# Differential attention and gated channel-mix layer with two layer norms

A Trainium2 kernel in raw Bass, and a series of changes to it. Each change is traced through the code, then its result is given.

The kernel projects Q and K, splits each into three bfloat16 parts, and walks 16 groups of four sub-heads, each group in 36 row-maximum units (`max_unit`) and ten score quads. TensorE computes the units into the two PSUM banks of `mx` and VectorE reduces them; `combine` forms the negated maxima, `turn_maxima` transposes them, and `copy_maxima` moves them to `max_rows`, from which SyncE's `place_maxima` puts them into extra rows of `qe`. TensorE then scores a group through `ex`, ScalarE takes the exponential into the five slots of `e_buf`, GpSimd masks the diagonals, and TensorE sums against the values into `acc`. The units of later groups are interleaved with the quads of the current one, and counting semaphores such as `maxed`, `negmax_done`, `negmax_turned`, `negmax_copied`, `scored` and `exped` order the engines. A tail on all engines normalises the attention, projects it, applies a layer norm, the gated channel mix and a second layer norm, and stores the result.

## The inputs

The reference program's inputs, by name, type and shape:

~~~text
L0_attn_x: float32 [2, 1024, 128]
L0_attn_Wq: float32 [128, 128]
L0_attn_Wk: float32 [128, 128]
L0_attn_Wv: float32 [128, 128]
L0_attn_Wo: float32 [128, 128]
L0_attn_lq1: float32 [4]
L0_attn_lk1: float32 [4]
L0_attn_lq2: float32 [4]
L0_attn_lk2: float32 [4]
L0_attn_rms_w: float32 [8]
L0_ffn_W_r: float32 [128, 128]
L0_ffn_W_k: float32 [128, 128]
L0_ffn_W_v: float32 [128, 128]
L0_ffn_mu_r: float32 [128]
L0_ffn_mu_k: float32 [128]
~~~

## The kernel

This version passes the check below.

~~~python
import math
from contextlib import ExitStack
import concourse.bass as bass
from concourse import mybir
F32 = mybir.dt.float32
BF16 = mybir.dt.bfloat16
ALU = mybir.AluOpType
ACT = mybir.ActivationFunctionType
AX = mybir.AxisListType
P = 128
BANK = 512
HEADS = 16
D = P // HEADS // 2
VW = 2 * D
SUBS = 4
STRIP = 32
LAMBDA_INIT = 0.8 - 0.6 * math.exp(-0.3 * 12)
RMS_EPS = 1e-5
LN_EPS = 1e-5
NEG = -1e30
TERMS = [(0, 0), (0, 1), (1, 0), (1, 1), (0, 2), (2, 0)]
KROWS = len(TERMS) * D
XROWS = KROWS + 2
MAX_UNITS = [
    ([(0, 0, 0, 1), (128, 2, 0, 3)], [0, 384]),
    ([(0, 4, 4, 1), (128, 6, 4, 3)], [0, 384]),
    ([(0, 3, 0, 4)], [384]),
    ([(0, 7, 4, 4)], [384]),
    ([(0, 4, 0, 4)], []),
    ([(0, 5, 0, 4)], []),
    ([(0, 6, 0, 4)], []),
    ([(0, 7, 0, 4)], []),
    ([(0, 1, 0, 2), (256, 5, 4, 2)], [128, 384]),
]
NU = len(MAX_UNITS) * SUBS
RING = NU + 1
QUADS = [
    (0, [(0, 0, 512)]),
    (0, [(1, 0, 384), (3, 384, 128)]),
    (0, [(2, 0, 256)]),
    (1, [(0, 0, 512)]),
    (1, [(1, 0, 512)]),
    (1, [(2, 0, 512)]),
    (1, [(3, 0, 512)]),
    (1, [(4, 0, 512)]),
    (1, [(5, 0, 384), (7, 384, 128)]),
    (1, [(6, 0, 256)]),
]
NQ = len(QUADS)
ESLOTS = 5
DIAG = [[col for kb, col, w in parts if kb // 4 == c] for c, parts in QUADS]
NSEL = sum(map(len, DIAG))
SEL_BY = [sum(map(len, DIAG[: k + 1])) for k in range(NQ)]
EARLY = 10
TQUAD = 7
UNITS_AT = [4, 4, 2, 4, 4, 4, 4, 4, 4, 2]
assert sum(UNITS_AT[:TQUAD]) == NU - EARLY and sum(UNITS_AT[TQUAD:]) == EARLY
def wait(eng, sem, value):
    if isinstance(value, int) and value <= 0:
        return
    eng.wait_ge(sem, value)
def build(nc, x, Wq, Wk, Wv, Wo, lq1, lk1, lq2, lk2, rms_w, W_r, W_k, W_v, mu_r, mu_k, out):
    B, S, _ = x.shape
    NB = S // P
    NT = B * NB
    NCH = NT * P // BANK
    GPB = 2 * HEADS // SUBS
    NG = B * GPB
    NSUB = NG * SUBS
    SCALE = D ** -0.5
    q_rows = nc.dram_tensor("q_rows", (NSUB, STRIP, S), BF16, kind="Internal").ap()
    k_rows = nc.dram_tensor("k_rows", (NSUB, STRIP, S), BF16, kind="Internal").ap()
    w_bounce = nc.dram_tensor("w_bounce", (HEADS, VW), F32, kind="Internal").ap()
    q_group = q_rows.rearrange("(n j) r t -> n (j r) t", j=SUBS)
    k_group = k_rows.rearrange("(n j) r t -> n (j r) t", j=SUBS)
    x_tiles = x.rearrange("b (n p) c -> p (b n) c", p=P)
    out_tiles = out.rearrange("b (n p) c -> p (b n) c", p=P)
    with ExitStack() as ctx:
        def sb(name, shape, dt=F32):
            return ctx.enter_context(nc.sbuf_tensor(name, shape, dt))
        def sem(name):
            return ctx.enter_context(nc.semaphore(name))
        x_tok = sb("x_tok", [P, NT, P])
        xT = sb("xT", [P, NT * P])
        wq_sb, wk_sb, wv_sb, wo_sb = (sb(n, [P, P]) for n in ("wq_sb", "wk_sb", "wv_sb", "wo_sb"))
        wf_sb = sb("wf_sb", [P, 3, P])
        wo_scaled = sb("wo_scaled", [P, P])
        w_cur = sb("w_cur", [P, 2, P])
        w_prev = sb("w_prev", [P, 2, P])
        wvT = sb("wvT", [P, P])
        mu = sb("mu", [P, 2])
        mu1 = sb("mu1", [P, 2])
        rms_col = sb("rms_col", [P, 1])
        rms_scaled = sb("rms_scaled", [P, 1])
        lam_in = sb("lam_in", [P, 4, D])
        lam_prod = sb("lam_prod", [P, 2, D])
        lam_sum = sb("lam_sum", [P, 2])
        lam_exp = sb("lam_exp", [P, 2])
        lam_neg = sb("lam_neg", [P, 1])
        identf = sb("identf", [P, P])
        identb = sb("identb", [P, P], BF16)
        ones_rows = sb("ones_rows", [P, S], BF16)
        mask_zero = sb("mask_zero", [P, 2, P], BF16)
        mask = sb("mask", [P, 2, P], BF16)
        parts = [[sb(f"part_{w}{a}", [P, B, S], BF16) for a in range(3)] for w in "qk"]
        rest = sb("rest", [P, 4, BANK])
        v_all = sb("v_all", [P, NG * NB * 2 * VW])
        v_grp = [sb(f"v_grp{i}", [P, NB, 2, STRIP]) for i in range(2)]
        qm = [sb(f"qm{i}", [P, S], BF16) for i in range(2)]
        km = [sb(f"km{i}", [P, S], BF16) for i in range(2)]
        qe = [sb(f"qe{i}", [P, S], BF16) for i in range(2)]
        ke = [sb(f"ke{i}", [P, S], BF16) for i in range(2)]
        part_max = sb("part_max", [P, SUBS, len(MAX_UNITS), 4])
        far_max = sb("far_max", [P, SUBS, 4])
        row_max = sb("row_max", [P, SUBS, NB])
        neg_max = sb("neg_max", [P, 2, SUBS, NB], BF16)
        max_rows = sb("max_rows", [2 * SUBS, S], BF16)
        e_buf = sb("e_buf", [P, ESLOTS, SUBS, BANK])
        o_rows = [sb(f"o_rows{c}", [P, BANK]) for c in range(2)]
        o_tok = sb("o_tok", [P, NG * NB * SUBS * (VW + 1)])
        ex = [ctx.enter_context(nc.psum_tensor(f"ex{i}", [P, 2, BANK], F32)) for i in range(2)]
        acc = [ctx.enter_context(nc.psum_tensor(f"acc{i}", [P, BANK], F32)) for i in range(2)]
        mx = [ctx.enter_context(nc.psum_tensor(f"mx{i}", [P, BANK], F32)) for i in range(2)]
        wide = [ex[0][:, 0, :], ex[0][:, 1, :], ex[1][:, 0, :], ex[1][:, 1, :]]
        narrow = [acc[0][:], acc[1][:], mx[0][:], mx[1][:]]
        names = """x_in wqk_in wv_in w_in small_in bounce_in
                   ident ones_set mask_set vpad_set xcol_set
                   xt_done xt_copied_a xt_copied_d proj_done hi_done rest_done mid_done lo_done
                   v_done v_copied wt_done wvt_copied wt_scaled lam_dots lam_exped lam_done rms_done
                   rows_b0 rows_b1 qkm_in0 qkm_in1 qke_in0 qke_in1 max_rows_in v_grp_set
                   max_scored maxed combined negmax_done negmax_turned negmax_copied
                   scored exped masked summed acc_copied acc_turned o_stored
                   normed_d attn_ready a_turned a_copied a_projected y_added stats1 x1_ready
                   x1_turned x1_copied k_scored r_scored k_relued r_gated k_squared o_scored z_steps z_ready
                   stats2 rms_rooted rooted1 rooted2 half_set quad_seen out_ready out_stored tail_d""".split()
        s = {n: sem(n) for n in names}
        s_qkm = [s["qkm_in0"], s["qkm_in1"]]
        s_qke = [s["qke_in0"], s["qke_in1"]]
        flat = e_buf[:].rearrange("p s j t -> p (s j t)")
        def reuse(lo, n, pattern, **sizes):
            return flat[:, lo:lo + n].rearrange(pattern, **sizes)
        NM = NG * NB
        o_scaled = reuse(0, NM * SUBS * VW, "p (m j w) -> p m j w", j=SUBS, w=VW)
        attn = reuse(4096, NM * 2 * VW, "p (m h w) -> p m h w", h=2, w=VW)
        attn_sq = reuse(6144, NM * 2 * VW, "p (m h w) -> p m h w", h=2, w=VW)
        attn_n = reuse(8192, NM * 2 * VW, "p (b q g h w) -> p b g q h w", b=B, q=NB, g=GPB, h=2)
        z0 = reuse(0, NT * P, "p (c t) -> p c t", c=NCH)
        z = reuse(2048, NT * P, "p (t c) -> p t c", t=NT)
        res = reuse(4096, NT * P, "p (t c) -> p t c", t=NT)
        y = xT[:].rearrange("p (t c) -> p t c", t=NT)
        r_den = sb("r_den", [P, NM, SUBS])
        ssum = sb("ssum", [P, NM * 2])
        rstd = sb("rstd", [P, NM * 2])
        attnT = sb("attnT", [P, NCH, BANK])
        st1 = sb("st1", [P, NT, 6])
        mv1 = sb("mv1", [P, NT, 2])
        ve1 = sb("ve1", [P, NT])
        rs1 = sb("rs1", [P, NT])
        x1 = sb("x1", [P, NT, P])
        x1T = sb("x1T", [P, B, 1 + S])
        k_relu = sb("k_relu", [P, NCH, BANK])
        k_act = sb("k_act", [P, NCH, BANK])
        r_gate = v_all[:].rearrange("p (c t) -> p c t", c=NCH)
        st2 = sb("st2", [P, NT, 6])
        mv2 = sb("mv2", [P, NT, 2])
        ve2 = sb("ve2", [P, NT])
        rs2 = sb("rs2", [P, NT])
        minus_half = sb("minus_half", [P, NM * 2])
        block = ctx.enter_context(nc.Block())
        def load_max_rows(sp, n, par):
            wait(sp, s["max_scored"], NU * (n - 1))
            sp.dma_start(qm[par][:], q_group[n]).then_inc(s_qkm[par], 16)
            sp.dma_start(km[par][:], k_group[n]).then_inc(s_qkm[par], 16)
        def load_exp_rows(sp, n, par):
            wait(sp, s["scored"], 2 * NQ * (n - 1))
            sp.dma_start(qe[par][:], q_group[n]).then_inc(s_qke[par], 16)
            sp.dma_start(ke[par][:], k_group[n]).then_inc(s_qke[par], 16)
        def place_maxima(sp, n, par, visit):
            wait(sp, s_qke[par], 32 * (visit + 1))
            wait(sp, s["negmax_copied"], n + 1)
            for e in range(2):
                sp.dma_start(qe[par][KROWS + e:P:STRIP, :], max_rows[SUBS * e:SUBS * (e + 1), :])\
                    .then_inc(s["max_rows_in"], 16)
        @block.sync
        def _(sp):
            sp.dma_start(x_tok[:], x_tiles).then_inc(s["x_in"], 16)
            sp.dma_start(wq_sb[:], Wq).then_inc(s["wqk_in"], 16)
            sp.dma_start(wk_sb[:], Wk).then_inc(s["wqk_in"], 16)
            sp.dma_start(wv_sb[:], Wv).then_inc(s["wv_in"], 16)
            sp.wait_ge(s["ones_set"], 1)
            for b, done in enumerate((s["rows_b0"], s["rows_b1"])):
                subs = slice(b * NSUB // B, (b + 1) * NSUB // B)
                for rows in (q_rows, k_rows):
                    for h in range(2):
                        lo = subs.start + h * P // 8
                        sp.dma_start(rows[lo:lo + P // 8, KROWS:STRIP, :], ones_rows[:]).then_inc(done, 16)
                for part, need in ((0, "hi_done"), (1, "mid_done"), (2, "lo_done")):
                    sp.wait_ge(s[need], 4 * (b + 1))
                    for w, rows in enumerate((q_rows, k_rows)):
                        for t, term in enumerate(TERMS):
                            if term[w] == part:
                                sp.dma_start(rows[subs, D * t:D * (t + 1), :], parts[w][part][:, b, :])\
                                    .then_inc(done, 16)
                if b == 0:
                    sp.wait_ge(done, 16 * (4 + 2 * len(TERMS)))
                    load_max_rows(sp, 0, 0)
                    load_max_rows(sp, 1, 1)
                    load_exp_rows(sp, 0, 0)
            place_maxima(sp, 0, 0, 0)
            def group(n, par, visit):
                if not isinstance(n, int) or n + 2 < NG:
                    load_max_rows(sp, n + 2, par)
                if not isinstance(n, int) or n + 1 < NG:
                    load_exp_rows(sp, n + 1, 1 - par)
                    place_maxima(sp, n + 1, 1 - par, visit + par)
            group(0, 0, 0)
            group(1, 1, 0)
            sp.wait_ge(s["rows_b1"], 16 * (4 + 2 * len(TERMS)))
            with sp.Fori(1, NG // 2 - 1) as i:
                group(2 * i, 0, i)
                group(2 * i + 1, 1, i)
            group(NG - 2, 0, NG // 2 - 1)
            group(NG - 1, 1, NG // 2 - 1)
            for c in range(NCH):
                sp.wait_ge(s["out_ready"], c + 1)
                sp.dma_start(out_tiles[:, 4 * c:4 * c + 4, :], res[:, 4 * c:4 * c + 4, :])\
                    .then_inc(s["out_stored"], 16)
            sp.wait_ge(s["out_stored"], 16 * NCH)
        v_view = v_all[:].rearrange("p (n k h w) -> p n k h w", n=NG, k=NB, h=2)
        @block.gpsimd
        def _(pool):
            pool.memset(identf[:], 0.0).then_inc(s["ident"], 1)
            pool.memset(identb[:], 0.0).then_inc(s["ident"], 1)
            pool.memset(mask_zero[:], 0.0).then_inc(s["ident"], 1)
            pool.memset(ones_rows[:], 1.0).then_inc(s["ones_set"], 1)
            pool.wait_ge(s["ident"], 3)
            for m in (identf, identb):
                pool.affine_select(out=m[:], in_=m[:], compare_op=ALU.not_equal, fill=1.0, base=0,
                                   pattern=[[-1, P]], channel_multiplier=1).then_inc(s["ident"], 1)
            pool.affine_select(out=mask[:], in_=mask_zero[:], compare_op=ALU.is_ge, fill=NEG, base=0,
                               pattern=[[0, 2], [-1, P]], channel_multiplier=1).then_inc(s["mask_set"], 1)
            for i in range(2):
                pool.memset(v_grp[i][:], 0.0).then_inc(s["vpad_set"], 1)
            pool.wait_ge(s["vpad_set"], 2)
            for i in range(2):
                pool.memset(v_grp[i][:, :, :, VW:VW + 1], 1.0).then_inc(s["vpad_set"], 1)
            pool.memset(x1T[:, :, 0:1], 0.0).then_inc(s["xcol_set"], 1)
            pool.memset(minus_half[:], -0.5).then_inc(s["half_set"], 1)
            pool.wait_ge(s["half_set"], 1)
            pool.wait_ge(s["vpad_set"], 4)
            def stage_values(n, par):
                wait(pool, s["summed"], NQ * (n - 1))
                pool.tensor_copy(v_grp[par][:, :, :, 0:VW], v_view[:, n]).then_inc(s["v_grp_set"], 1)
            pool.wait_ge(s["v_copied"], NCH)
            stage_values(0, 0)
            def group(n, par):
                for k in range(NQ):
                    if DIAG[k]:
                        pool.wait_ge(s["exped"], 2 * NQ * n + 2 * k + 2).then_inc(s["quad_seen"], 1)
                    for col in DIAG[k]:
                        e = e_buf[:, k % ESLOTS, :, col:col + P]
                        pool.affine_select(out=e, in_=e, compare_op=ALU.is_ge, fill=0.0, base=0,
                                           pattern=[[0, SUBS], [1, P]], channel_multiplier=-1)\
                            .then_inc(s["masked"], 1)
                    if k == 2 and not (isinstance(n, int) and n + 1 >= NG):
                        stage_values(n + 1, 1 - par)
            group(0, 0)
            group(1, 1)
            with pool.Fori(1, NG // 2 - 1) as i:
                group(2 * i, 0)
                group(2 * i + 1, 1)
            group(NG - 2, 0)
            group(NG - 1, 1)
            pool.wait_ge(s["tail_d"], 7)
            pool.tensor_tensor(rstd[:], ssum[:], minus_half[:], ALU.pow).then_inc(s["rms_rooted"], 1)
            for ve, rs, stats, rooted in ((ve1, rs1, s["stats1"], s["rooted1"]), (ve2, rs2, s["stats2"], s["rooted2"])):
                for ch in range(NCH):
                    pool.wait_ge(stats, 9 * ch + 9)
                    tiles = slice(4 * ch, 4 * ch + 4)
                    pool.tensor_tensor(rs[:, tiles], ve[:, tiles], minus_half[:, tiles], ALU.pow).then_inc(rooted, 1)
        @block.tensor
        def _(pe):
            def max_unit(n, par, k):
                matmuls, diags = MAX_UNITS[k // SUBS]
                j = k % SUBS
                bank = mx[(par + k) % 2]
                if k == 0:
                    wait(pe, s_qkm[par], 32 * (n // 2 + 1) if isinstance(n, int) else 16 * (n - par) + 32)
                if k == 1:
                    wait(pe, s["negmax_copied"], n)
                else:
                    wait(pe, s["maxed"], NU * n + (k - 1 if k >= 2 else 0))
                for i, col in enumerate(diags):
                    pe.matmul(bank[:, col:col + P], identb[:], mask[:, 0, :], start=i == 0, stop=False,
                              skip_group_check=True)
                rows = slice(STRIP * j, STRIP * j + KROWS)
                for i, (col, qb, kb, nk) in enumerate(matmuls):
                    last = pe.matmul(bank[:, col:col + P * nk], qm[par][rows, P * qb:P * (qb + 1)],
                                     km[par][rows, P * kb:P * (kb + nk)], start=not diags and i == 0,
                                     stop=i == len(matmuls) - 1, skip_group_check=True)
                last.then_inc(s["max_scored"], 1)
            def turn_maxima(n, par):
                pe.wait_ge(s["negmax_done"], n + 1)
                turned = mx[(par + NU) % 2][:].bitcast(BF16)
                for qb in range(NB):
                    last = pe.transpose(turned[0:2 * SUBS, P * qb:P * (qb + 1)],
                                        neg_max[:].rearrange("p e j q -> p q (e j)")[:, qb, :], identb[:])
                last.then_inc(s["negmax_turned"], 1)
            def score_pair(n, par, k, p):
                if k == 0 and p == 0:
                    wait(pe, s_qke[par], 32 * (n // 2 + 1) if isinstance(n, int) else 16 * (n - par) + 32)
                    pe.wait_ge(s["max_rows_in"], 32 * n + 32)
                wait(pe, s["exped"], 2 * NQ * n + 2 * (k - 1) + p + 1)
                c, blocks = QUADS[k]
                for jj in range(2):
                    j = 2 * p + jj
                    rows = slice(STRIP * j, STRIP * j + XROWS)
                    for kb, col, w in blocks:
                        q1 = BANK * (c + 1)
                        last = pe.matmul(ex[p][:, jj, col:col + w], ke[par][rows, P * kb:P * (kb + 1)],
                                         qe[par][rows, q1 - w:q1], start=True, stop=True)
                last.then_inc(s["scored"], 1)
            def sum_quad(n, par, k):
                c, blocks = QUADS[k]
                if k == 0:
                    pe.wait_ge(s["v_grp_set"], n + 1)
                if k in (0, 3):
                    wait(pe, s["o_stored"], 2 * n + c - 1)
                pe.wait_ge(s["exped"], 2 * NQ * n + 2 * k + 2)
                if DIAG[k]:
                    pe.wait_ge(s["masked"], NSEL * n + SEL_BY[k])
                for kb, col, w in blocks:
                    for j in range(SUBS):
                        last = pe.matmul(acc[c][STRIP * j:STRIP * (j + 1), BANK - w:BANK],
                                         v_grp[par][:, kb, j // 2, :],
                                         e_buf[:, k % ESLOTS, j, col:col + w],
                                         start=k in (0, 3), stop=k in (2, NQ - 1), skip_group_check=True)
                last.then_inc(s["summed"], 1)
            def turn_sums(n, c):
                pe.wait_ge(s["acc_copied"], 2 * n + c + 1)
                for qb in range(4):
                    last = pe.transpose(acc[c][:, P * qb:P * (qb + 1)], o_rows[c][:, P * qb:P * (qb + 1)],
                                        identf[:])
                last.then_inc(s["acc_turned"], 1)
            pe.wait_ge(s["ident"], 5)
            pe.wait_ge(s["x_in"], 16)
            for t in range(NT):
                last = pe.transpose(wide[t // 4][:, P * (t % 4):P * (t % 4 + 1)], x_tok[:, t, :], identf[:])
                if t % 4 == 3:
                    last.then_inc(s["xt_done"], 1)
            pe.wait_ge(s["wqk_in"], 32)
            for ch in range(NCH):
                if ch % 2 == 0:
                    pe.wait_ge(s["xt_copied_a"], ch // 2 + 1)
                else:
                    pe.wait_ge(s["xt_copied_d"], ch // 2 + 1)
                for w, weights in enumerate((wq_sb, wk_sb)):
                    m = 2 * ch + w
                    wait(pe, s["rest_done"], m - 3)
                    pe.matmul(narrow[m % 4], weights[:], xT[:, BANK * ch:BANK * (ch + 1)], start=True,
                              stop=True).then_inc(s["proj_done"], 1)
            pe.wait_ge(s["wv_in"], 16)
            for t in range(NT):
                last = pe.matmul(wide[t // 4][:, P * (t % 4):P * (t % 4 + 1)], xT[:, P * t:P * (t + 1)],
                                 wv_sb[:], start=True, stop=True)
                if t % 4 == 3:
                    last.then_inc(s["v_done"], 1)
            pe.wait_ge(s["w_in"], 16 * 4)
            pe.wait_ge(s["v_copied"], NCH)
            for i in range(3):
                last = pe.transpose(wide[0][:, P * i:P * (i + 1)], wf_sb[:, i, :], identf[:])
            last.then_inc(s["wt_done"], 1)
            pe.wait_ge(s["mask_set"], 1)
            pe.wait_ge(s["rest_done"], 2 * NCH)
            for k in range(NU):
                max_unit(0, 0, k)
            turn_maxima(0, 0)
            for k in range(EARLY):
                max_unit(1, 1, k)
            pe.wait_ge(s["wvt_copied"], 1)
            pe.wait_ge(s["wt_scaled"], 4)
            def group(n, par):
                static = isinstance(n, int)
                for k in range(NQ):
                    if k < TQUAD:
                        units = [] if static and n + 1 >= NG else \
                            [(n + 1, 1 - par, EARLY + sum(UNITS_AT[:k]) + u) for u in range(UNITS_AT[k])]
                    else:
                        units = [] if static and n + 2 >= NG else \
                            [(n + 2, par, sum(UNITS_AT[TQUAD:k]) + u) for u in range(UNITS_AT[k])]
                    turn = k == TQUAD and not (static and n + 1 >= NG)
                    before = 0 if turn else len(units) - 1
                    for u in units[:min(before, 1)]:
                        max_unit(*u)
                    score_pair(n, par, k, 0)
                    for u in units[1:min(before, 2)]:
                        max_unit(*u)
                    score_pair(n, par, k, 1)
                    for u in units[2:before]:
                        max_unit(*u)
                    if k == 0:
                        if not (static and n == 0):
                            sum_quad(n - 1, 1 - par, NQ - 1)
                    else:
                        sum_quad(n, par, k - 1)
                    if k == 1 and not (static and n == 0):
                        turn_sums(n - 1, 1)
                    if k == 4:
                        turn_sums(n, 0)
                    if turn:
                        turn_maxima(n + 1, 1 - par)
                    for u in units[before:]:
                        max_unit(*u)
            group(0, 0)
            group(1, 1)
            with pe.Fori(1, NG // 2 - 1) as i:
                group(2 * i, 0)
                group(2 * i + 1, 1)
            group(NG - 2, 0)
            group(NG - 1, 1)
            sum_quad(NG - 1, 1, NQ - 1)
            turn_sums(NG - 1, 1)
            attn_tiles = reuse(8192, NT * P, "p (t e) -> p t e", t=NT)
            pe.wait_ge(s["attn_ready"], 1)
            for ch in range(NCH):
                for i in range(4):
                    t = 4 * ch + i
                    last = pe.transpose(wide[ch][:, P * i:P * (i + 1)], attn_tiles[:, t, :],
                                        identf[:])
                last.then_inc(s["a_turned"], 1)
            pe.wait_ge(s["rms_done"], 2)
            for ch in range(NCH):
                pe.wait_ge(s["a_copied"], ch + 1)
                if ch == 0:
                    pe.wait_ge(s["o_stored"], 2 * NG)
                for i in range(4):
                    last = pe.matmul(narrow[ch][:, P * i:P * (i + 1)], attnT[:, ch, P * i:P * (i + 1)],
                                     wo_scaled[:], start=True, stop=True)
                last.then_inc(s["a_projected"], 1)
            for ch in range(NCH):
                pe.wait_ge(s["x1_ready"], ch + 1)
                for i in range(4):
                    last = pe.transpose(wide[ch][:, P * i:P * (i + 1)], x1[:, 4 * ch + i, :], identf[:])
                last.then_inc(s["x1_turned"], 1)
            pe.wait_ge(s["xcol_set"], 1)
            for ch in range(NCH):
                b, t0 = ch * BANK // S, ch * BANK % S
                pe.wait_ge(s["x1_copied"], ch + 1)
                pe.wait_ge(s["y_added"], ch + 1)
                pe.matmul(narrow[ch], w_cur[:, 1, :], x1T[:, b, 1 + t0:1 + t0 + BANK], start=True, stop=False)
                pe.matmul(narrow[ch], w_prev[:, 1, :], x1T[:, b, t0:t0 + BANK], start=False, stop=True)\
                    .then_inc(s["k_scored"], 1)
                for i in range(4):
                    o = wide[ch][:, P * i:P * (i + 1)]
                    t1 = t0 + P * i
                    pe.matmul(o, x1T[:, b, 1 + t1:1 + t1 + P], w_cur[:, 0, :], start=True, stop=False)
                    last = pe.matmul(o, x1T[:, b, t1:t1 + P], w_prev[:, 0, :], start=False, stop=True)
                last.then_inc(s["r_scored"], 1)
            for ch in range(NCH):
                pe.wait_ge(s["k_squared"], ch + 1)
                for i in range(4):
                    last = pe.matmul(narrow[ch][:, P * i:P * (i + 1)], k_act[:, ch, P * i:P * (i + 1)], wvT[:],
                                     start=True, stop=True)
                last.then_inc(s["o_scored"], 1)
        o_view = o_tok[:].rearrange("p (n c q j w) -> p n c q j w", n=NG, c=2, q=4, j=SUBS)
        @block.scalar
        def _(act):
            act.dma_start(wo_sb[:], Wo).then_inc(s["w_in"], 16)
            for i, w in enumerate((W_r, W_k, W_v)):
                act.dma_start(wf_sb[:, i, :], w).then_inc(s["w_in"], 16)
            for i, m in enumerate((mu_r, mu_k)):
                act.dma_start(mu[:, i:i + 1], m.unsqueeze(1)).then_inc(s["small_in"], 16)
            for i, l in enumerate((lq1, lq2, lk1, lk2)):
                act.dma_start(lam_in[:, i, :], l.partition_broadcast(P)).then_inc(s["small_in"], 16)
            act.dma_start(w_bounce, rms_w.partition_broadcast(HEADS)).then_inc(s["bounce_in"], 16)
            act.wait_ge(s["bounce_in"], 16)
            act.dma_start(rms_col[:], w_bounce.rearrange("h w -> (h w)").unsqueeze(1)).then_inc(s["small_in"], 16)
            for ch in range(0, NCH, 2):
                act.wait_ge(s["xt_done"], ch + 1)
                nc.scalar.copy(xT[:, BANK * ch:BANK * (ch + 1)], wide[ch]).then_inc(s["xt_copied_a"], 1)
            def high(m):
                act.wait_ge(s["proj_done"], m + 1)
                nc.scalar.activation(parts[m % 2][0][:].rearrange("p b t -> p (b t)")[:, BANK * (m // 2):BANK * (m // 2 + 1)],
                                     narrow[m % 4], ACT.Copy, scale=SCALE if m % 2 == 0 else 1.0)\
                    .then_inc(s["hi_done"], 1)
            def middle(m):
                act.wait_ge(s["rest_done"], m + 1)
                nc.scalar.copy(parts[m % 2][1][:].rearrange("p b t -> p (b t)")[:, BANK * (m // 2):BANK * (m // 2 + 1)],
                               rest[:, m % 4, :]).then_inc(s["mid_done"], 1)
            high(0)
            for m in range(1, 2 * NCH):
                high(m)
                middle(m - 1)
            middle(2 * NCH - 1)
            act.wait_ge(s["lam_dots"], 2)
            nc.scalar.activation(lam_exp[:], lam_sum[:], ACT.Exp).then_inc(s["lam_exped"], 1)
            act.wait_ge(s["wt_done"], 1)
            nc.scalar.copy(wvT[:], wide[0][:, 2 * P:3 * P]).then_inc(s["wvt_copied"], 1)
            def take_sums(n, c):
                act.wait_ge(s["summed"], NQ * n + (3 if c == 0 else NQ))
                wait(act, s["acc_turned"], 2 * n + c - 1)
                nc.scalar.copy(o_rows[c][:], acc[c][:]).then_inc(s["acc_copied"], 1)
            def store_sums(n, c):
                act.wait_ge(s["acc_turned"], 2 * n + c + 1)
                nc.scalar.copy(o_view[:, n, c],
                               acc[c][:].rearrange("p (q j w) -> p q j w", q=4, j=SUBS)[:, :, :, 0:VW + 1])\
                    .then_inc(s["o_stored"], 1)
            def group(n, par):
                static = isinstance(n, int)
                for k in range(NQ):
                    used = max(col + w for _, col, w in QUADS[k][1])
                    for p in range(2):
                        act.wait_ge(s["scored"], 2 * NQ * n + 2 * k + p + 1)
                        if p == 0:
                            wait(act, s["summed"], NQ * n + k - ESLOTS + 1)
                        nc.scalar.activation(e_buf[:, k % ESLOTS, 2 * p:2 * p + 2, 0:used], ex[p][:, :, 0:used],
                                             ACT.Exp).then_inc(s["exped"], 1)
                    if k == 0 and not (static and n == 0):
                        take_sums(n - 1, 1)
                    if k == 2 and not (static and n == 0):
                        store_sums(n - 1, 1)
                    if k == 3:
                        take_sums(n, 0)
                    if k == 5:
                        store_sums(n, 0)
            group(0, 0)
            group(1, 1)
            with act.Fori(1, NG // 2 - 1) as i:
                group(2 * i, 0)
                group(2 * i + 1, 1)
            group(NG - 2, 0)
            group(NG - 1, 1)
            take_sums(NG - 1, 1)
            store_sums(NG - 1, 1)
            for ch in range(NCH):
                act.wait_ge(s["a_turned"], ch + 1)
                nc.scalar.copy(attnT[:, ch, :], wide[ch]).then_inc(s["a_copied"], 1)
            for ch in range(NCH):
                b, t0 = ch * BANK // S, ch * BANK % S
                act.wait_ge(s["x1_turned"], ch + 1)
                nc.scalar.copy(x1T[:, b, 1 + t0:1 + t0 + BANK], wide[ch]).then_inc(s["x1_copied"], 1)
            for ch in range(NCH):
                act.wait_ge(s["k_scored"], ch + 1)
                nc.scalar.activation(k_relu[:, ch, :], narrow[ch], ACT.Relu).then_inc(s["k_relued"], 1)
                act.wait_ge(s["r_scored"], ch + 1)
                nc.scalar.activation(r_gate[:, ch, :], wide[ch], ACT.Sigmoid).then_inc(s["r_gated"], 1)
        @block.vector
        def _(dve):
            for ch in range(1, NCH, 2):
                dve.wait_ge(s["xt_done"], ch + 1)
                nc.vector.tensor_copy(xT[:, BANK * ch:BANK * (ch + 1)], wide[ch]).then_inc(s["xt_copied_d"], 1)
            def remainder(m):
                dve.wait_ge(s["hi_done"], m + 1)
                wait(dve, s["lo_done"], m - 3)
                hi = parts[m % 2][0][:].rearrange("p b t -> p (b t)")[:, BANK * (m // 2):BANK * (m // 2 + 1)]
                nc.vector.scalar_tensor_tensor(out=rest[:, m % 4, :], in0=narrow[m % 4],
                                               scalar=SCALE if m % 2 == 0 else 1.0, in1=hi, op0=ALU.mult,
                                               op1=ALU.subtract).then_inc(s["rest_done"], 1)
            def low(m):
                dve.wait_ge(s["mid_done"], m + 1)
                cols = slice(BANK * (m // 2), BANK * (m // 2 + 1))
                mid, lo = (parts[m % 2][a][:].rearrange("p b t -> p (b t)")[:, cols] for a in (1, 2))
                nc.vector.tensor_tensor(lo, rest[:, m % 4, :], mid, ALU.subtract).then_inc(s["lo_done"], 1)
            remainder(0)
            for m in range(1, 2 * NCH):
                remainder(m)
                low(m - 1)
            low(2 * NCH - 1)
            for ch in range(NCH):
                b, kb = ch // 2, ch % 2 * 4
                dve.wait_ge(s["v_done"], ch + 1)
                src = wide[ch].rearrange("p (k g w) -> p k g w", k=4, g=GPB)
                dst = v_all[:].rearrange("p (b g k w) -> p b k g w", b=B, g=GPB, k=NB)[:, b, kb:kb + 4]
                nc.vector.tensor_copy(dst, src).then_inc(s["v_copied"], 1)
            dve.wait_ge(s["small_in"], 16 * 7)
            nc.vector.tensor_tensor(lam_prod[:], lam_in[:, 0:2, :], lam_in[:, 2:4, :], ALU.mult)\
                .then_inc(s["lam_dots"], 1)
            dve.wait_ge(s["lam_dots"], 1)
            nc.vector.tensor_reduce(lam_sum[:], lam_prod[:], AX.X, ALU.add).then_inc(s["lam_dots"], 1)
            nc.vector.tensor_scalar(rms_scaled[:], rms_col[:], 1.0 - LAMBDA_INIT, None, ALU.mult)\
                .then_inc(s["rms_done"], 1)
            nc.vector.tensor_scalar(mu1[:], mu[:], -1.0, 1.0, ALU.mult, ALU.add).then_inc(s["wt_scaled"], 1)
            dve.wait_ge(s["rms_done"], 1)
            dve.wait_ge(s["w_in"], 16 * 4)
            nc.vector.tensor_scalar(wo_scaled[:], wo_sb[:], rms_scaled[:], None, ALU.mult).then_inc(s["rms_done"], 1)
            dve.wait_ge(s["lam_exped"], 1)
            nc.vector.scalar_tensor_tensor(out=lam_neg[:], in0=lam_exp[:, 1:2], scalar=-LAMBDA_INIT,
                                           in1=lam_exp[:, 0:1], op0=ALU.add, op1=ALU.subtract)\
                .then_inc(s["lam_done"], 1)
            dve.wait_ge(s["wt_done"], 1)
            dve.wait_ge(s["wvt_copied"], 1)
            dve.wait_ge(s["wt_scaled"], 1)
            for i in range(2):
                src = wide[0][:, P * i:P * (i + 1)]
                nc.vector.tensor_scalar(w_cur[:, i, :], src, mu[:, i:i + 1], None, ALU.mult)
                nc.vector.tensor_scalar(w_prev[:, i, :], src, mu1[:, i:i + 1], None, ALU.mult)\
                    .then_inc(s["wt_scaled"], 1)
            dve.wait_ge(s["wt_scaled"], 3)
            nc.vector.memset(far_max[:], 0.0).then_inc(s["wt_scaled"], 1)
            def max_unit(n, par, k):
                dve.wait_ge(s["max_scored"], NU * n + k + 1)
                u, j = divmod(k, SUBS)
                if k == 0:
                    wait(dve, s["combined"], 5 * n)
                nc.vector.tensor_reduce(part_max[:, j, u, :],
                                        mx[(par + k) % 2][:].rearrange("p (a b) -> p a b", a=4), AX.X, ALU.max)\
                    .then_inc(s["maxed"], 1)
            def copy_maxima(n, par):
                wait(dve, s["max_rows_in"], 32 * n)
                dve.wait_ge(s["negmax_turned"], n + 1)
                nc.vector.tensor_copy(max_rows[:], mx[(par + NU) % 2][0:2 * SUBS, :].bitcast(BF16))\
                    .then_inc(s["negmax_copied"], 1)
            def combine(n):
                dve.wait_ge(s["maxed"], NU * (n + 1))
                wait(dve, s["negmax_done"], n)
                wait(dve, s["negmax_turned"], n)
                nc.vector.tensor_reduce(row_max[:, :, 2:8:4], part_max[:, :, 0:2, 1:4], AX.X, ALU.max)\
                    .then_inc(s["combined"], 1)
                nc.vector.tensor_reduce(row_max[:, :, 3:8:4], part_max[:, :, 2:4, :], AX.X, ALU.max)\
                    .then_inc(s["combined"], 1)
                nc.vector.tensor_reduce(row_max[:, :, 1:8:4],
                                        part_max[:, :, 8, :].rearrange("p j (a b) -> p j a b", a=2),
                                        AX.X, ALU.max).then_inc(s["combined"], 1)
                nc.vector.tensor_copy(row_max[:, :, 0:8:4], part_max[:, :, 0:2, 0]).then_inc(s["combined"], 1)
                nc.vector.tensor_reduce(far_max[:], part_max[:, :, 4:8, :], AX.X, ALU.max)\
                    .then_inc(s["combined"], 1)
                dve.wait_ge(s["combined"], 5 * n + 5)
                nc.vector.tensor_tensor(row_max[:, :, 4:8], row_max[:, :, 4:8], far_max[:], ALU.max)\
                    .then_inc(s["normed_d"], 1)
                dve.wait_ge(s["normed_d"], 2 * n + 1)
                nc.vector.tensor_scalar(neg_max[:, 0], row_max[:], -1.0, None, ALU.mult).then_inc(s["normed_d"], 1)
                dve.wait_ge(s["normed_d"], 2 * n + 2)
                nc.vector.scalar_tensor_tensor(out=neg_max[:, 1], in0=row_max[:], scalar=-1.0,
                                               in1=neg_max[:, 0], op0=ALU.mult, op1=ALU.subtract)\
                    .then_inc(s["negmax_done"], 1)
            for k in range(NU):
                max_unit(0, 0, k)
            combine(0)
            copy_maxima(0, 0)
            for k in range(EARLY):
                max_unit(1, 1, k)
            def group(n, par):
                static = isinstance(n, int)
                if not (static and n + 1 >= NG):
                    for k in range(EARLY, NU):
                        max_unit(n + 1, 1 - par, k)
                    combine(n + 1)
                    copy_maxima(n + 1, 1 - par)
                if not (static and n + 2 >= NG):
                    for k in range(EARLY):
                        max_unit(n + 2, par, k)
            group(0, 0)
            group(1, 1)
            with dve.Fori(1, NG // 2 - 1) as i:
                group(2 * i, 0)
                group(2 * i + 1, 1)
            group(NG - 2, 0)
            sums = o_tok[:].rearrange("p (m j w) -> p m j w", j=SUBS, w=VW + 1)
            dve.wait_ge(s["o_stored"], 2 * NG)
            nc.vector.reciprocal(r_den[:], sums[:, :, :, VW]).then_inc(s["tail_d"], 1)
            dve.wait_ge(s["tail_d"], 1)
            dve.wait_ge(s["lam_done"], 1)
            nc.vector.tensor_scalar(r_den[:, :, 1::2], r_den[:, :, 1::2], lam_neg[:], None, ALU.mult)\
                .then_inc(s["tail_d"], 1)
            dve.wait_ge(s["tail_d"], 2)
            rd = r_den[:].rearrange("p m j -> p (m j)").unsqueeze(2).broadcast_to([P, NG * NB * SUBS, VW])
            nc.vector.tensor_tensor(o_scaled.rearrange("p m j w -> p (m j) w"),
                                    sums[:, :, :, 0:VW].rearrange("p m j w -> p (m j) w"), rd, ALU.mult)\
                .then_inc(s["tail_d"], 1)
            dve.wait_ge(s["tail_d"], 3)
            nc.vector.tensor_tensor(attn, o_scaled[:, :, 0::2, :], o_scaled[:, :, 1::2, :], ALU.add)\
                .then_inc(s["tail_d"], 1)
            dve.wait_ge(s["tail_d"], 4)
            nc.vector.tensor_tensor(attn_sq, attn, attn, ALU.mult).then_inc(s["tail_d"], 1)
            dve.wait_ge(s["tail_d"], 5)
            nc.vector.tensor_reduce(ssum[:], attn_sq.rearrange("p m h w -> p (m h) w"), AX.X, ALU.add)\
                .then_inc(s["tail_d"], 1)
            dve.wait_ge(s["tail_d"], 6)
            nc.vector.tensor_scalar(ssum[:], ssum[:], 1.0 / VW, RMS_EPS, ALU.mult, ALU.add)\
                .then_inc(s["tail_d"], 1)
            dve.wait_ge(s["tail_d"], 7)
            dve.wait_ge(s["rms_rooted"], 1)
            for b in range(B):
                ms = slice(b * GPB * NB, (b + 1) * GPB * NB)
                rs = rstd[:].rearrange("p (b g q h) -> p b g q h", b=B, g=GPB, h=2)[:, b]
                last = nc.vector.tensor_tensor(attn_n[:, b], attn[:, ms].rearrange("p (g q) h w -> p g q h w", g=GPB),
                                               rs.unsqueeze(4).broadcast_to([P, GPB, NB, 2, VW]), ALU.mult)
            last.then_inc(s["attn_ready"], 1)
            def layer_norm(src, st, mv, ve, rs, dst, ch, stats, rooted, ready):
                for i in range(4):
                    nc.vector.bn_stats(st[:, 4 * ch + i, :], src[:, 4 * ch + i, :]).then_inc(stats, 1)
                dve.wait_ge(stats, 9 * ch + 4)
                for i in range(4):
                    nc.vector.bn_aggr(mv[:, 4 * ch + i, :], st[:, 4 * ch + i, :]).then_inc(stats, 1)
                dve.wait_ge(stats, 9 * ch + 8)
                nc.vector.tensor_scalar(ve[:, 4 * ch:4 * ch + 4], mv[:, 4 * ch:4 * ch + 4, 1], LN_EPS, None,
                                        ALU.add).then_inc(stats, 1)
                dve.wait_ge(rooted, ch + 1)
                for i in range(4):
                    t = 4 * ch + i
                    last = nc.vector.tensor_scalar(dst[:, t, :], src[:, t, :], mv[:, t, 0:1], rs[:, t:t + 1],
                                                   ALU.subtract, ALU.mult)
                last.then_inc(ready, 1)
            for ch in range(NCH):
                dve.wait_ge(s["a_projected"], ch + 1)
                nc.vector.tensor_tensor(y[:, 4 * ch:4 * ch + 4, :], narrow[ch].rearrange("p (t c) -> p t c", t=4),
                                        x_tok[:, 4 * ch:4 * ch + 4, :], ALU.add).then_inc(s["y_added"], 1)
                dve.wait_ge(s["y_added"], ch + 1)
                layer_norm(y, st1, mv1, ve1, rs1, x1, ch, s["stats1"], s["rooted1"], s["x1_ready"])
            for ch in range(NCH):
                dve.wait_ge(s["k_relued"], ch + 1)
                nc.vector.tensor_tensor(k_act[:, ch, :], k_relu[:, ch, :], k_relu[:, ch, :], ALU.mult)\
                    .then_inc(s["k_squared"], 1)
            for ch in range(NCH):
                dve.wait_ge(s["r_gated"], ch + 1)
                dve.wait_ge(s["o_scored"], ch + 1)
                nc.vector.tensor_tensor(z0[:, ch, :], narrow[ch], r_gate[:, ch, :], ALU.mult)\
                    .then_inc(s["z_steps"], 1)
                dve.wait_ge(s["z_steps"], ch + 1)
                nc.vector.tensor_tensor(z[:, 4 * ch:4 * ch + 4, :], z0[:, ch, :].rearrange("p (t c) -> p t c", t=4),
                                        x1[:, 4 * ch:4 * ch + 4, :], ALU.add).then_inc(s["z_ready"], 1)
                dve.wait_ge(s["z_ready"], ch + 1)
                layer_norm(z, st2, mv2, ve2, rs2, res, ch, s["stats2"], s["rooted2"], s["out_ready"])
_INS = ["L0_attn_x", "L0_attn_Wq", "L0_attn_Wk", "L0_attn_Wv", "L0_attn_Wo", "L0_attn_lq1", "L0_attn_lk1",
        "L0_attn_lq2", "L0_attn_lk2", "L0_attn_rms_w", "L0_ffn_W_r", "L0_ffn_W_k", "L0_ffn_W_v",
        "L0_ffn_mu_r", "L0_ffn_mu_k"]
def kernel(**inputs):
    import numpy as _np
    import concourse.bacc as _bacc
    from concourse import mybir as _mybir
    from concourse.bass_utils import run_bass_kernel_spmd as _run
    nc = _bacc.Bacc("TRN2", target_bir_lowering=False, num_devices=1)
    arrays, args = {}, []
    for name in _INS:
        a = _np.ascontiguousarray(inputs[name])
        arrays[f"in_{name}"] = a
        args.append(nc.dram_tensor(f"in_{name}", a.shape, _mybir.dt.from_np(a.dtype), kind="ExternalInput").ap())
    shape = inputs["L0_attn_x"].shape
    args.append(nc.dram_tensor("out_0", shape, _mybir.dt.float32, kind="ExternalOutput").ap())
    build(nc, *args)
    r = _run(nc, [arrays], core_ids=[0])
    return r.results[0]["out_0"]
~~~

## The check

Each version is built for the chip and then run in the instruction-level simulator with its race detector on. The run must end, and the outputs must be finite and agree with the reference within bounds. A version can fail by a data race (a PSUM bank conflict among them), a semaphore race, a deadlock, NaN or inf, wrong values, a read of memory that it has not written, or a refusal by the build. The simulator fills memory that was never written with NaN and refuses most reads of bytes that still belong to an earlier tile.

## Change 1, to the kernel above

This one passes the check and is taken as given; some later changes start from it.

~~~diff
--- before.py
+++ after.py
@@ -496,6 +496,11 @@
             nc.scalar.activation(lam_exp[:], lam_sum[:], ACT.Exp).then_inc(s["lam_exped"], 1)
             act.wait_ge(s["wt_done"], 1)
             nc.scalar.copy(wvT[:], wide[0][:, 2 * P:3 * P]).then_inc(s["wvt_copied"], 1)
+            def copy_maxima(n, par):
+                wait(act, s["max_rows_in"], 32 * n)
+                act.wait_ge(s["negmax_turned"], n + 1)
+                nc.scalar.copy(max_rows[:], mx[(par + NU) % 2][0:2 * SUBS, :].bitcast(BF16))\
+                    .then_inc(s["negmax_copied"], 1)
             def take_sums(n, c):
                 act.wait_ge(s["summed"], NQ * n + (3 if c == 0 else NQ))
                 wait(act, s["acc_turned"], 2 * n + c - 1)
~~~

## Change 2, to the kernel above

~~~diff
--- before.py
+++ after.py
@@ -51,9 +51,9 @@
 DIAG = [[col for kb, col, w in parts if kb // 4 == c] for c, parts in QUADS]
 NSEL = sum(map(len, DIAG))
 SEL_BY = [sum(map(len, DIAG[: k + 1])) for k in range(NQ)]
-EARLY = 10
+EARLY = 11
 TQUAD = 7
-UNITS_AT = [4, 4, 2, 4, 4, 4, 4, 4, 4, 2]
+UNITS_AT = [4, 4, 3, 4, 3, 4, 3, 4, 4, 3]
 assert sum(UNITS_AT[:TQUAD]) == NU - EARLY and sum(UNITS_AT[TQUAD:]) == EARLY
 def wait(eng, sem, value):
     if isinstance(value, int) and value <= 0:
~~~

The change raises `EARLY` from 10 to 11 and redistributes `UNITS_AT` over the ten quads of a group. Two things are to be checked: whether TensorE and VectorE still run every `max_unit` of a group once and in the same order, and whether every unit of group n + 1 is issued before `turn_maxima` waits on `negmax_done`.

`UNITS_AT` now begins 4+4+3+4+3+4+3 = 25 = 36 − 11 and ends 4+4+3 = 11. On TensorE `EARLY + sum(UNITS_AT[:k]) + u` runs over 11 to 35 of group n + 1, and `sum(UNITS_AT[TQUAD:k]) + u` over 0 to 10 of group n + 2. With four entries outside quad 7 `before` is 3 and the slices hold 1, 1, 1 and 1. With three it is 2 and they hold 1, 1, 0 and 1. VectorE runs `range(EARLY, NU)`, `combine`, `copy_maxima`, then `range(EARLY)`. Both engines follow one order, and the bank `(par + k) % 2` depends on `par` and `k` alone.

Quad 6 issues units 33 to 35, the last of group n + 1. Quad 7 sets `before = 0`, so `turn_maxima(n + 1, 1 - par)` comes ahead of its four units. Its wait for `negmax_done` n + 2 needs `combine(n + 1)`, which needs `maxed` 36(n + 2) and `negmax_turned` n + 1; all of that work is already issued. Unit 1 of group n + 2 then waits for the copy that this turn enables.

Verdict: it passes the check.

Result: the version passed the check.

## Change 3, on top of change 1

~~~diff
--- before.py
+++ after.py
@@ -131,7 +131,7 @@
                    max_scored maxed combined negmax_done negmax_turned negmax_copied
                    scored exped masked summed acc_copied acc_turned o_stored
                    normed_d attn_ready a_turned a_copied a_projected y_added stats1 x1_ready
-                   x1_turned x1_copied k_scored r_scored k_relued r_gated k_squared o_scored z_steps z_ready
+                   x1_turned x1_copied k_scored r_scored k_relued r_exped k_squared o_scored z_steps z_ready
                    stats2 rms_rooted rooted1 rooted2 half_set quad_seen out_ready out_stored tail_d""".split()
         s = {n: sem(n) for n in names}
         s_qkm = [s["qkm_in0"], s["qkm_in1"]]
@@ -147,6 +147,7 @@
         z0 = reuse(0, NT * P, "p (c t) -> p c t", c=NCH)
         z = reuse(2048, NT * P, "p (t c) -> p t c", t=NT)
         res = reuse(4096, NT * P, "p (t c) -> p t c", t=NT)
+        r_one = reuse(6144, NT * P, "p (c t) -> p c t", c=NCH)
         y = xT[:].rearrange("p (t c) -> p t c", t=NT)
         r_den = sb("r_den", [P, NM, SUBS])
         ssum = sb("ssum", [P, NM * 2])
@@ -160,7 +161,8 @@
         x1T = sb("x1T", [P, B, 1 + S])
         k_relu = sb("k_relu", [P, NCH, BANK])
         k_act = sb("k_act", [P, NCH, BANK])
-        r_gate = v_all[:].rearrange("p (c t) -> p c t", c=NCH)
+        r_exp = v_all[:].rearrange("p (c t) -> p c t", c=NCH)
+        r_sig = attnT
         st2 = sb("st2", [P, NT, 6])
         mv2 = sb("mv2", [P, NT, 2])
         ve2 = sb("ve2", [P, NT])
@@ -388,15 +390,13 @@
                     else:
                         units = [] if static and n + 2 >= NG else \
                             [(n + 2, par, sum(UNITS_AT[TQUAD:k]) + u) for u in range(UNITS_AT[k])]
-                    turn = k == TQUAD and not (static and n + 1 >= NG)
-                    before = 0 if turn else len(units) - 1
-                    for u in units[:min(before, 1)]:
-                        max_unit(*u)
                     score_pair(n, par, k, 0)
-                    for u in units[1:min(before, 2)]:
+                    if k == TQUAD and not (static and n + 1 >= NG):
+                        turn_maxima(n + 1, 1 - par)
+                    for u in units[:1]:
                         max_unit(*u)
                     score_pair(n, par, k, 1)
-                    for u in units[2:before]:
+                    for u in units[1:2]:
                         max_unit(*u)
                     if k == 0:
                         if not (static and n == 0):
@@ -407,9 +407,7 @@
                         turn_sums(n - 1, 1)
                     if k == 4:
                         turn_sums(n, 0)
-                    if turn:
-                        turn_maxima(n + 1, 1 - par)
-                    for u in units[before:]:
+                    for u in units[2:]:
                         max_unit(*u)
             group(0, 0)
             group(1, 1)
@@ -510,6 +508,7 @@
                 nc.scalar.copy(o_view[:, n, c],
                                acc[c][:].rearrange("p (q j w) -> p q j w", q=4, j=SUBS)[:, :, :, 0:VW + 1])\
                     .then_inc(s["o_stored"], 1)
+            copy_maxima(0, 0)
             def group(n, par):
                 static = isinstance(n, int)
                 for k in range(NQ):
@@ -528,6 +527,8 @@
                         take_sums(n, 0)
                     if k == 5:
                         store_sums(n, 0)
+                    if k == TQUAD and not (static and n + 1 >= NG):
+                        copy_maxima(n + 1, 1 - par)
             group(0, 0)
             group(1, 1)
             with act.Fori(1, NG // 2 - 1) as i:
@@ -548,7 +549,7 @@
                 act.wait_ge(s["k_scored"], ch + 1)
                 nc.scalar.activation(k_relu[:, ch, :], narrow[ch], ACT.Relu).then_inc(s["k_relued"], 1)
                 act.wait_ge(s["r_scored"], ch + 1)
-                nc.scalar.activation(r_gate[:, ch, :], wide[ch], ACT.Sigmoid).then_inc(s["r_gated"], 1)
+                nc.scalar.activation(r_exp[:, ch, :], wide[ch], ACT.Exp, scale=-1.0).then_inc(s["r_exped"], 1)
         @block.vector
         def _(dve):
             for ch in range(1, NCH, 2):
@@ -610,11 +611,6 @@
                 nc.vector.tensor_reduce(part_max[:, j, u, :],
                                         mx[(par + k) % 2][:].rearrange("p (a b) -> p a b", a=4), AX.X, ALU.max)\
                     .then_inc(s["maxed"], 1)
-            def copy_maxima(n, par):
-                wait(dve, s["max_rows_in"], 32 * n)
-                dve.wait_ge(s["negmax_turned"], n + 1)
-                nc.vector.tensor_copy(max_rows[:], mx[(par + NU) % 2][0:2 * SUBS, :].bitcast(BF16))\
-                    .then_inc(s["negmax_copied"], 1)
             def combine(n):
                 dve.wait_ge(s["maxed"], NU * (n + 1))
                 wait(dve, s["negmax_done"], n)
@@ -641,7 +637,6 @@
             for k in range(NU):
                 max_unit(0, 0, k)
             combine(0)
-            copy_maxima(0, 0)
             for k in range(EARLY):
                 max_unit(1, 1, k)
             def group(n, par):
@@ -650,7 +645,6 @@
                     for k in range(EARLY, NU):
                         max_unit(n + 1, 1 - par, k)
                     combine(n + 1)
-                    copy_maxima(n + 1, 1 - par)
                 if not (static and n + 2 >= NG):
                     for k in range(EARLY):
                         max_unit(n + 2, par, k)
@@ -717,11 +711,16 @@
                 nc.vector.tensor_tensor(k_act[:, ch, :], k_relu[:, ch, :], k_relu[:, ch, :], ALU.mult)\
                     .then_inc(s["k_squared"], 1)
             for ch in range(NCH):
-                dve.wait_ge(s["r_gated"], ch + 1)
+                dve.wait_ge(s["r_exped"], ch + 1)
+                nc.vector.tensor_scalar(r_one[:, ch, :], r_exp[:, ch, :], 1.0, None, ALU.add)\
+                    .then_inc(s["z_steps"], 1)
+                dve.wait_ge(s["z_steps"], 3 * ch + 1)
+                nc.vector.reciprocal(r_sig[:, ch, :], r_one[:, ch, :]).then_inc(s["z_steps"], 1)
+                dve.wait_ge(s["z_steps"], 3 * ch + 2)
                 dve.wait_ge(s["o_scored"], ch + 1)
-                nc.vector.tensor_tensor(z0[:, ch, :], narrow[ch], r_gate[:, ch, :], ALU.mult)\
+                nc.vector.tensor_tensor(z0[:, ch, :], narrow[ch], r_sig[:, ch, :], ALU.mult)\
                     .then_inc(s["z_steps"], 1)
-                dve.wait_ge(s["z_steps"], ch + 1)
+                dve.wait_ge(s["z_steps"], 3 * ch + 3)
                 nc.vector.tensor_tensor(z[:, 4 * ch:4 * ch + 4, :], z0[:, ch, :].rearrange("p (t c) -> p t c", t=4),
                                         x1[:, 4 * ch:4 * ch + 4, :], ALU.add).then_inc(s["z_ready"], 1)
                 dve.wait_ge(s["z_ready"], ch + 1)
~~~

The change moves `copy_maxima` from VectorE to ScalarE, issues `turn_maxima` between the two `score_pair` calls, and computes the sigmoid as exp, add and reciprocal through `r_one` and `r_sig`. Two things are to be checked: whether the wait on `negmax_copied` in `max_unit` can always be met by ScalarE's `copy_maxima`, and whether the storage behind `r_one` and `r_sig` has no pending reader when it is overwritten.

TensorE waits on `negmax_copied` only at `k == 1`. In quad 7 it issues `score_pair(n, par, k, 0)`, `turn_maxima`, unit 0 of group n + 2, `score_pair(n, par, k, 1)`, and then unit 1, which needs n + 2. ScalarE reaches `copy_maxima(n + 1, 1 - par)` after exponentials that need `scored` 20n + 15 and 20n + 16, both issued ahead of unit 1. The copy needs `negmax_turned` n + 2, from the turn just issued, whose `negmax_done` n + 2 rests on units issued through quad 6, and `max_rows_in` 32(n + 1), which quad 0 of group n already awaited. `copy_maxima(0, 0)` stands before ScalarE's first group, so unit 1 of group 1 gets its count of 1.

`r_one` covers elements 6144 to 8191 of `e_buf`, the bytes of `attn_sq`, whose one reader raises `tail_d` to 6, awaited by VectorE. `r_sig` is `attnT`, read by the projection matmuls. VectorE awaits `a_projected` 1 to 4 earlier, and matmuls complete in program order (the Trainium skill, "TensorE: Matmul & The Clock Gate"). The three `z_steps` increments per chunk match the waits `3 * ch + 1` to `3 * ch + 3`.

Verdict: it passes the check.

Result: the version passed the check.

## Change 4, on top of change 3

~~~diff
--- before.py
+++ after.py
@@ -51,9 +51,9 @@
 DIAG = [[col for kb, col, w in parts if kb // 4 == c] for c, parts in QUADS]
 NSEL = sum(map(len, DIAG))
 SEL_BY = [sum(map(len, DIAG[: k + 1])) for k in range(NQ)]
-EARLY = 10
+EARLY = 11
 TQUAD = 7
-UNITS_AT = [4, 4, 2, 4, 4, 4, 4, 4, 4, 2]
+UNITS_AT = [4, 4, 3, 4, 3, 4, 3, 4, 4, 3]
 assert sum(UNITS_AT[:TQUAD]) == NU - EARLY and sum(UNITS_AT[TQUAD:]) == EARLY
 def wait(eng, sem, value):
     if isinstance(value, int) and value <= 0:
@@ -508,7 +508,6 @@
                 nc.scalar.copy(o_view[:, n, c],
                                acc[c][:].rearrange("p (q j w) -> p q j w", q=4, j=SUBS)[:, :, :, 0:VW + 1])\
                     .then_inc(s["o_stored"], 1)
-            copy_maxima(0, 0)
             def group(n, par):
                 static = isinstance(n, int)
                 for k in range(NQ):
@@ -527,8 +526,6 @@
                         take_sums(n, 0)
                     if k == 5:
                         store_sums(n, 0)
-                    if k == TQUAD and not (static and n + 1 >= NG):
-                        copy_maxima(n + 1, 1 - par)
             group(0, 0)
             group(1, 1)
             with act.Fori(1, NG // 2 - 1) as i:
~~~

The change raises `EARLY` to 11, redistributes `UNITS_AT`, and removes the two ScalarE calls of `copy_maxima`. Two things are to be checked: whether the new `UNITS_AT` split keeps the `max_unit` order the same on TensorE and VectorE, and whether `max_rows` is filled and `negmax_copied` reaches the values that `place_maxima` and `max_unit` wait for.

The first seven entries of `UNITS_AT` sum to 25 and the last three to 11, so TensorE issues units 11 to 35 of group n + 1, then 0 to 10 of group n + 2. VectorE's `range(EARLY, NU)` and `range(EARLY)` give the same sequence. The split holds.

`negmax_copied` is incremented only inside `copy_maxima`. The version it starts from has that function on ScalarE alone, with the two calls that this diff deletes, so the count stays 0. After `turn_maxima(0, 0)`, TensorE issues unit 0 of group 1, taking `max_scored` to 37, and stops at unit 1, where `wait(pe, s["negmax_copied"], n)` needs 1. SyncE stops in `place_maxima(sp, 0, 0, 0)`, which also needs 1.

No other engine can raise it. VectorE waits for `max_scored` 38 from that stopped unit 1. ScalarE waits for `scored` 1, which TensorE issues only after its prologue, and GpSimd waits for `exped` 2 from ScalarE. `max_rows` also has no writer left, but SyncE stops before the DMA that would read it. The run deadlocks.

Verdict: it deadlocks.

Result: the version deadlocked.

~~~text
DeadlockException: Deadlock detected!
simulate(): machine quiescent with 63 timeline(s) still parked — deadlock:
  core 0 I-104: parked on SemWait { wait: SyncWait { sync_type: semaphore, id: 141, ant_name: Some("negmax_copied"), wait_mode: sem_ge_imm, wait_value: Some(1), wait_reg: None }, receive_overhead_ns: 0 }
  core 0 I-232: parked on SemWait { wait: SyncWait { sync_type: semaphore, id: 143, ant_name: Some("exped"), wait_mode: sem_ge_imm, wait_value: Some(2), wait_reg: None }, receive_overhead_ns: 8 }
  core 0 I-2588: parked on SemWait { wait: SyncWait { sync_type: semaphore, id: 142, ant_name: Some("scored"), wait_mode: sem_ge_imm, wait_value: Some(1), wait_reg: None }, receive_overhead_ns: 8 }
[cut]
~~~

## Change 5, on top of change 1

~~~diff
--- before.py
+++ after.py
@@ -388,15 +388,13 @@
                     else:
                         units = [] if static and n + 2 >= NG else \
                             [(n + 2, par, sum(UNITS_AT[TQUAD:k]) + u) for u in range(UNITS_AT[k])]
-                    turn = k == TQUAD and not (static and n + 1 >= NG)
-                    before = 0 if turn else len(units) - 1
-                    for u in units[:min(before, 1)]:
-                        max_unit(*u)
                     score_pair(n, par, k, 0)
-                    for u in units[1:min(before, 2)]:
+                    if k == TQUAD and not (static and n + 1 >= NG):
+                        turn_maxima(n + 1, 1 - par)
+                    for u in units[:1]:
                         max_unit(*u)
                     score_pair(n, par, k, 1)
-                    for u in units[2:before]:
+                    for u in units[1:2]:
                         max_unit(*u)
                     if k == 0:
                         if not (static and n == 0):
@@ -407,9 +405,7 @@
                         turn_sums(n - 1, 1)
                     if k == 4:
                         turn_sums(n, 0)
-                    if turn:
-                        turn_maxima(n + 1, 1 - par)
-                    for u in units[before:]:
+                    for u in units[2:]:
                         max_unit(*u)
             group(0, 0)
             group(1, 1)
~~~

The change issues `turn_maxima` between the two `score_pair` calls of quad `TQUAD` and places the units of every quad after the first `score_pair`. Two things are to be checked: whether VectorE can complete `combine` and `copy_maxima` without work that TensorE issues after its waits on `negmax_done` and `negmax_copied`, and whether no bank of `mx` is overwritten before its reader finishes.

Quads 0 to 6 issue units 10 to 35 of group n + 1, and quad 7 then waits for `negmax_done` n + 2 in `turn_maxima`. VectorE's `combine(n + 1)` needs `maxed` 36(n + 2) from those units and `negmax_turned` n + 1 from the previous turn. `copy_maxima(n + 1, 1 - par)` needs `negmax_turned` n + 2, from the turn just issued, and `max_rows_in` 32(n + 1), awaited by the first score of group n. Unit 1 of group n + 2, which waits for `negmax_copied` n + 2, stands behind all of it. `combine` needs nothing issued after the wait on `negmax_done`, and `copy_maxima` nothing issued after the wait on `negmax_copied`.

Take q as the parity of group n + 1. Unit 34 and the turn use `mx[q]`, and `negmax_done` follows the reading of all 36 units. Unit 35 and unit 0 of group n + 2 use `mx[1 - q]`, and unit 0 waits for `maxed` 36(n + 2). Unit 1 returns to `mx[q]` after the copy, and each later unit k awaits the reader of k − 2. So no TensorE write meets a VectorE read of one bank, the overlap that the Trainium skill, "PSUM — Partial Sum Buffer", calls a collision.

Verdict: it passes the check.

Result: the version passed the check.
